# A change to a kernel

A Trainium2 kernel in raw Bass. Each change is traced through the code before it is run; then its result is given, and at the end why.

## The inputs

From the reference program:

~~~python
kernel_name = 'mk_macaron_d1_jaxref_r8_9ac9f4'
~~~

The reference program's inputs, by name, type and shape:

~~~text
L0_attn_hidden_states: float32 [4, 256, 512]
L0_attn_in_proj_w: float32 [18560, 512]
L0_attn_conv_w: float32 [10240, 1, 4]
L0_attn_conv_b: float32 [10240]
L0_attn_dt_bias: float32 [128]
L0_attn_D: float32 [128]
L0_attn_norm_w: float32 [8192]
L0_attn_out_proj_w: float32 [512, 8192]
L0_ffn_base_W: float32 [512, 512]
L0_ffn_router_W: float32 [8, 512]
L0_ffn_lora_A: float32 [8, 512, 16]
L0_ffn_lora_B: float32 [8, 16, 512]
~~~

## The kernel

This version passes the check below. Parts that the changes do not touch are left out, as marked.

~~~python
from contextlib import ExitStack
import concourse.bass as bass
from concourse import mybir
F32 = mybir.dt.float32
F32R = mybir.dt.float32r
ALU = mybir.AluOpType
ACT = mybir.ActivationFunctionType
AX = mybir.AxisListType
P = 128
BATCH, SEQ, HID = 4, 256, 512
TOK = BATCH * SEQ
TT = TOK // P
KT = HID // P
NH, HD = 128, 64
NG = 8
GH = NH // NG
CH = P
TAPS = 4
INTER = NH * HD
XT = INTER // NG // P
WPG = 2 + 2 * XT
HALF = 512
HB = HALF // SEQ
STEPS = 2 * XT
UNITS = 4 + STEPS
OUTS = 16
SUMS = STEPS - 2
QUAD = XT // 2
PAIR = SEQ + CH
NE, RANK = 8, 16
LORA = NE * RANK
LN_EPS = 1e-5
RMS_EPS = 1e-5
DT_MIN, DT_MAX = 0.001, 100.0
MASKED = 1e30
class Chip:
    pass
def place_constants(nc, ctx, m):
    def sb(name, shape, dt=F32):
        return ctx.enter_context(nc.sbuf_tensor(name, shape, dt))
# ... lines 41 to 48 left out
    m.ncs = sb("ncs", [P, TT, NH])
    m.dtt = sb("dtt", [P, TT, NH])
    m.stat = sb("stat", [P, TT, 6])
    m.mv = sb("mv", [P, TT, 2])
    m.bank = [ctx.enter_context(nc.psum_tensor(f"bank{i}", [P, HALF], F32)) for i in range(8)]
class LayerNorm:
    NAMES = ["stats", "mv", "eps", "sqrt", "rstd", "nmr", "xn", "xt", "hhi", "hlo"]
# ... lines 56 to 69 left out
    def root(self, act, h):
        act.wait_ge(self.s["eps"], h + 1)
        r = self.rstd[:, 4 * h:4 * h + 4]
        self.nc.scalar.activation(r, r, ACT.Sqrt).then_inc(self.s["sqrt"], 1)
# ... lines 74 to 107 left out
        first, end = 4 * h, 4 * h + 4
# ... lines 109 to 114 left out
def three_pass(nc, out, w_hi, w_lo, x_hi, x_lo, first, last):
    nc.tensor.matmul(out, w_hi, x_hi, start=first, stop=False)
    nc.tensor.matmul(out, w_hi, x_lo, start=False, stop=False)
    return nc.tensor.matmul(out, w_lo, x_hi, start=False, stop=last)
def semaphores(nc, ctx, prefix, names):
    return {n: ctx.enter_context(nc.semaphore(f"{prefix}_{n}")) for n in names}
def ffn_phase(nc, m, tag, x_dram, out_dram, base_wt, router_wt, lora_a, lora_b, dt_of=None):
    with ExitStack() as ctx:
        def sb(name, shape, dt=F32):
            return ctx.enter_context(nc.sbuf_tensor(f"{tag}_{name}", shape, dt))
# ... lines 125 to 128 left out
        xs = [ctx.enter_context(nc.semaphore(f"{tag}_x{t}")) for t in range(TT)] if x_dram is not None else None
# ... lines 130 to 150 left out
        MID_BANK, LT_BANK, WT_BANK = m.bank[2], m.bank[3], m.bank[5]
        OUT_BANK = (m.bank[4], m.bank[6], m.bank[7])
# ... lines 153 to 423 left out
class DtPart:
    def __init__(self, nc, ctx, m, tag, xn, w_dt, dt_bias, ncs_dram):
        def sb(name, shape, dt=F32):
            return ctx.enter_context(nc.sbuf_tensor(f"dt_{name}", shape, dt))
# ... lines 428 to 437 left out
        self.v, self.a, self.e, self.u, self.ln1p, self.dt, self.ncs = (
            sb(n, [P, 2, HALF]) for n in ("v", "a", "e", "u", "ln1p", "dt", "ncs"))
# ... lines 440 to 458 left out
    def project(self, pe, h):
        nc, m, s = self.nc, self.m, self.s
        pe.wait_ge(s["w_lo"], 1)
        pe.wait_ge(self.ln.s["hlo"], 4 * h + 4)
        at = slice(h * HALF, (h + 1) * HALF)
        for k in range(KT):
            last = three_pass(nc, m.bank[3 - h][:, :], self.w_hi[:, k, :], self.w_lo[:, k, :],
                              m.h_hi[:, k, at], m.h_lo[:, k, at], k == 0, k == KT - 1)
        last.then_inc(s["dt"], 1)
# ... lines 468 to 482 left out
        v, e, u, ln1p, dt, ncs, rest = (a[:, h, :] for a in (self.v, self.e, self.u, self.ln1p, self.dt, self.ncs, self.a))
# ... lines 484 to 522 left out
def mixer_phase(nc, m, w_in, conv_w, conv_b, d_skip, norm_w, w_out, ncs_dram):
    with ExitStack() as ctx:
        def sb(name, shape, dt=F32):
            return ctx.enter_context(nc.sbuf_tensor(f"mx_{name}", shape, dt))
        s = semaphores(nc, ctx, "mx", [
            "mask", "const_in", "const", "proj", "gate", "xt", "y", "cb", "out", "ss",
            "evac", "th", "tg", "decay", "sq", "yhi", "whi", "wohi", "gcopy", "root",
            "tap", "conv", "mix", "xd", "sg", "ysb", "cbt", "gsum", "outsb", "ms", "inv", "wolo",
            "yg", "ylo", "ssum", "wlo", "masked0", "masked1"])
        raw_in = [ctx.enter_context(nc.semaphore(f"mx_raw_in{i}")) for i in range(3)]
        wo_in = [ctx.enter_context(nc.semaphore(f"mx_wo_in{i}")) for i in range(2)]
        cs_in = [ctx.enter_context(nc.semaphore(f"mx_cs_in{i}")) for i in range(2)]
# ... lines 535 to 540 left out
        cw_raw = sb("cw_raw", [P, 2 + XT, TAPS])
        cb_raw = sb("cb_raw", [P, 2 + XT])
        d_raw = sb("d_raw", [P, XT])
        nw = sb("nw", [P, XT])
        cw = sb("cw", [P, 2 + XT, TAPS])
        cb = sb("cb", [P, 2 + XT])
        dh = sb("dh", [P, XT])
        gdt = sb("gdt", [P, TT, GH])
        gncs = sb("gncs", [P, TT, GH])
# ... lines 550 to 552 left out
        xd = sb("xd", [P, 2, HB * 2, 2, HD])
        mix = sb("mix", [P, 2, HB, 2, PAIR])
        cbt = sb("cbt", [P, 2, HB, PAIR])
        mask = sb("mask", [P, CH])
# ... lines 557 to 560 left out
        rms = sb("rms", [P, 2, 4])
        X_BANK, G_BANK, T_BANK, Y_BANK, O_BANK = m.bank[0:2], m.bank[2], m.bank[3], m.bank[4:6], m.bank[6:8]
        B_UNIT, C_UNIT = 0, 1
        def unit_of(u):
            if u < 4:
                return u % 2, u // 2, u % 2
            st = u - 4
            return 2 + 2 * (st // 2), st % 2, 2 + st // 2
        def w_freed(eng, g, w):
            p = w - 3
            if p < 0:
                eng.wait_ge(s["proj"], 1 + UNITS * g)
                eng.wait_ge(s["gate"], 1 + STEPS * g)
            elif p < 2:
                eng.wait_ge(s["proj"], 1 + UNITS * g + p + 3)
            elif p % 2 == 0:
                eng.wait_ge(s["proj"], 1 + UNITS * g + 4 + p)
            else:
                eng.wait_ge(s["gate"], 1 + STEPS * g + p - 1)
        def start_at_one(eng, sems):
            for sem in sems:
                eng.sem_inc(sem, 1)
        block = ctx.enter_context(nc.Block())
        @block.sync
        def _(sp):
            def load_w(g, w):
                if w < 3:
                    sp.wait_ge(s["wlo"], 1 + WPG * g)
                else:
                    sp.wait_ge(s["wlo"], 1 + WPG * g + w - 2)
                sp.dma_start(w_raw[:, w % 3, :, :], w_in[g, w, :, :, :]).then_inc(raw_in[w % 3], 16)
            def load_wo(g, j):
                sp.wait_ge(s["wolo"], 1 + XT * g + max(j - 1, 0))
                sp.dma_start(wo_raw[:, j % 2, :], w_out[g, j, :, :]).then_inc(wo_in[j % 2], 16)
            def load_cs(g, st):
                sp.wait_ge(s["decay"], 1 + STEPS * g + max(st - 1, 0))
                src = ncs_dram[g, st // 2, :, st % 2, :].partition_broadcast(P)
                sp.dma_start(csb[:, st % 2, :, :], src).then_inc(cs_in[st % 2], 16)
            with sp.Fori(0, NG) as g:
                sp.wait_ge(s["wolo"], 1 + XT * g)
                sp.dma_start(cw_raw[:, :, :], conv_w[g, :, :, :]).then_inc(s["const_in"], 16)
                sp.dma_start(cb_raw[:, :], conv_b[g, :, :]).then_inc(s["const_in"], 16)
                sp.dma_start(nw[:, :], norm_w[g, :, :]).then_inc(s["const_in"], 16)
                for hd in range(2):
                    sp.dma_start(d_raw[hd * HD:(hd + 1) * HD, :],
                                 d_skip[g, hd, :].partition_broadcast(HD)).then_inc(s["const_in"], 16)
                for w in range(3):
                    load_w(g, w)
                load_cs(g, 0)
                load_w(g, 3)
                load_wo(g, 0)
                load_cs(g, 1)
                load_w(g, 4)
                for st in range(STEPS):
                    if st + 5 < WPG:
                        load_w(g, st + 5)
                    if st + 2 < STEPS:
                        load_cs(g, st + 2)
                    if st % 2 == 1 and (st + 1) // 2 < XT:
                        load_wo(g, (st + 1) // 2)
        @block.gpsimd
        def _(pool):
            start_at_one(pool, [s["yg"], s["ylo"], s["ssum"], s["wlo"], s["masked1"]])
            nc.gpsimd.memset(mask[:, :], 0.0).then_inc(s["mask"], 1)
            pool.wait_ge(s["mask"], 1)
            nc.gpsimd.affine_select(out=mask[:, :], in_=mask[:, :], compare_op=ALU.is_ge, fill=MASKED, base=0,
                                    pattern=[[1, CH]], channel_multiplier=-1).then_inc(s["mask"], 1)
            pool.wait_ge(s["mask"], 2)
            def split_w(g, w):
                pool.wait_ge(s["whi"], 1 + WPG * g + w + 1)
                nc.gpsimd.tensor_tensor(w_lo[:, w % 3, :, :], w_raw[:, w % 3, :, :],
                                        w_hi[:, w % 3, :, :].bitcast(F32), ALU.subtract).then_inc(s["wlo"], 1)
            def mask_second(g, st):
                i = st % 2
                pool.wait_ge(cs_in[i], 16 * (STEPS // 2 * g + st // 2 + 1))
                pool.wait_ge(s["y"], 1 + STEPS * g + max(st - 1, 0))
                rows = csb[:, i, :, :].rearrange("p h (b l) -> p b h l", b=HB)[:, :, :, CH:SEQ]
                nc.gpsimd.tensor_tensor(mix[:, i, :, :, SEQ:PAIR], rows,
                                        mask[:, :].unsqueeze(1).unsqueeze(1).to_broadcast([P, HB, 2, CH]),
                                        ALU.add).then_inc(s["masked1"], 1)
            def gate_y(g, st):
                pool.wait_ge(s["ysb"], 1 + STEPS * g + st + 1)
                pool.wait_ge(s["sg"], 1 + STEPS * g + st + 1)
                i = st % 2
                nc.gpsimd.tensor_tensor(y[:, i, :], y[:, i, :], sg[:, i, :], ALU.mult).then_inc(s["yg"], 1)
            def split_y(g, st):
                i = st % 2
                pool.wait_ge(s["yhi"], 1 + STEPS * g + st + 1)
                nc.gpsimd.tensor_tensor(m.yg_lo[:, st // 2 % QUAD, i, :], y[:, i, :],
                                        m.yg_hi[:, st // 2 % QUAD, i, :].bitcast(F32),
                                        ALU.subtract).then_inc(s["ylo"], 1)
            def sum_squares(g, st):
                i = st % 2
                pool.wait_ge(s["sq"], 1 + STEPS * g + st + 1)
                if st >= 4:
                    pool.wait_ge(s["ssum"], 1 + SUMS * g + st - 3)
                nc.gpsimd.tensor_tensor(ssum[:, i, :], ssum[:, i, :], sq[:, i, :], ALU.add).then_inc(s["ssum"], 1)
            with pool.Fori(0, NG) as g:
                for w in range(3):
                    split_w(g, w)
                mask_second(g, 0)
                split_w(g, 3)
                for st in range(STEPS + 1):
                    if st >= 1:
                        gate_y(g, st - 1)
                    if st + 1 < STEPS:
                        mask_second(g, st + 1)
                    if st + 4 < WPG:
                        split_w(g, st + 4)
                    if st >= 1:
                        split_y(g, st - 1)
                    if st >= 3:
                        sum_squares(g, st - 1)
        @block.scalar
        def _(act):
            start_at_one(act, [s["evac"], s["th"], s["tg"], s["decay"], s["sq"], s["yhi"], s["whi"], s["wohi"], s["gcopy"], s["root"]])
            def split_w(g, w):
                act.wait_ge(raw_in[w % 3], 16 * (WPG // 3 * g + w // 3 + 1))
                w_freed(act, g, w)
                nc.scalar.activation(w_hi[:, w % 3, :, :], w_raw[:, w % 3, :, :], ACT.Copy).then_inc(s["whi"], 1)
            def split_wo(g, j):
                act.wait_ge(wo_in[j % 2], 16 * (XT // 2 * g + j // 2 + 1))
                act.wait_ge(s["out"], 1 + OUTS * g + (8 if j >= QUAD else 0))
                nc.scalar.activation(wo_hi[:, j % QUAD, :], wo_raw[:, j % 2, :], ACT.Copy,
                                     scale=nw[:, j:j + 1]).then_inc(s["wohi"], 1)
            def evacuate(g, u):
                _, _, c = unit_of(u)
                act.wait_ge(s["proj"], 1 + UNITS * g + u + 1)
                if u < 4:
                    act.wait_ge(s["ysb"], 1 + STEPS * g)
                elif u < 8:
                    act.wait_ge(s["cb"], 1 + 2 * g + (u - 4) // 2 + 1)
                else:
                    act.wait_ge(s["ysb"], 1 + STEPS * g + u - 7)
                nc.scalar.activation(acc[:, u % 4, :, :], X_BANK[u % 2][:, :].rearrange("p (b t) -> p b t", b=HB),
                                     ACT.Identity, bias=cb[:, c:c + 1],
                                     scale=cw[:, c, TAPS - 1:TAPS]).then_inc(s["evac"], 1)
            def tanh_conv(g, u):
                act.wait_ge(s["tap"], 1 + (TAPS - 1) * (UNITS * g + u + 1))
                act.wait_ge(s["conv"], 1 + UNITS * g + max(u - 1, 0))
                nc.scalar.activation(th[:, u % 2, :], acc[:, u % 4, :, :].rearrange("p b t -> p (b t)"),
                                     ACT.Tanh).then_inc(s["th"], 1)
            def decay_from_first(g, st):
                i, j, hf = st % 2, st // 2, st % 2
                act.wait_ge(s["masked0"], 1 + STEPS * g + st + 1)
                act.wait_ge(s["y"], 1 + STEPS * g + max(st - 1, 0))
                for b in range(HB):
                    for hd in range(2):
                        tile, head = 2 * (HB * hf + b), 2 * j + hd
                        nc.scalar.activation(mix[:, i, b, hd, 0:SEQ], csb[:, i, hd, b * SEQ:(b + 1) * SEQ], ACT.Exp,
                                             bias=gncs[:, tile, head:head + 1], scale=-1.0)
            def decay_from_second(g, st):
                i, j, hf = st % 2, st // 2, st % 2
                act.wait_ge(s["masked1"], 1 + STEPS * g + st + 1)
                for b in range(HB):
                    for hd in range(2):
                        tile, head = 2 * (HB * hf + b) + 1, 2 * j + hd
                        last = nc.scalar.activation(mix[:, i, b, hd, SEQ:PAIR], mix[:, i, b, hd, SEQ:PAIR], ACT.Exp,
                                                    bias=gncs[:, tile, head:head + 1], scale=-1.0)
                last.then_inc(s["decay"], 1)
# ... lines 721 to 724 left out
            def round_y(g, st):
                q, i = st // 8, st % 2
                act.wait_ge(s["yg"], 1 + STEPS * g + st + 1)
                act.wait_ge(s["out"], 1 + OUTS * g + (4 * (i + 1) if q else 0))
                nc.scalar.activation(m.yg_hi[:, st // 2 % QUAD, i, :], y[:, i, :], ACT.Copy).then_inc(s["yhi"], 1)
            def square(g, st):
                i = st % 2
                if st < 2:
                    act.wait_ge(s["ss"], 1 + 2 * g)
                else:
                    act.wait_ge(s["ssum"], 1 + SUMS * g + max(st - 3, 0))
                nc.scalar.activation(ssum[:, i, :] if st < 2 else sq[:, i, :], y[:, i, :], ACT.Square).then_inc(s["sq"], 1)
            def keep_quad(g, hf, tiles):
                for t in tiles:
                    n = 4 * hf + t
                    act.wait_ge(s["out"], 1 + OUTS * g + n + 1)
                    act.wait_ge(s["outsb"], 1 + 8 * g)
                    nc.scalar.activation(m.gacc[:, n, :], O_BANK[n % 2][:, :], ACT.Copy).then_inc(s["gcopy"], 1)
            with act.Fori(0, NG) as g:
                for w in range(3):
                    split_w(g, w)
                act.wait_ge(s["const"], 1 + 5 * g + 5)
                evacuate(g, 0)
                decay_from_first(g, 0)
                evacuate(g, 1)
                tanh_conv(g, 0)
                decay_from_second(g, 0)
                evacuate(g, 2)
                tanh_conv(g, 1)
                split_w(g, 3)
                evacuate(g, 3)
                tanh_conv(g, 2)
                evacuate(g, 4)
                tanh_conv(g, 3)
                tanh_conv(g, 4)
                for st in range(STEPS):
                    if st + 1 < STEPS:
                        decay_from_first(g, st + 1)
                    if st + 4 < WPG:
                        split_w(g, st + 4)
                    if st >= 1:
                        round_y(g, st - 1)
                    if st in (8, 9):
                        square(g, st - 1)
                        keep_quad(g, st - 8, range(2))
                        decay_from_second(g, st + 1)
                        keep_quad(g, st - 8, range(2, 4))
                        evacuate(g, st + 5)
                    else:
                        if st + 1 < STEPS:
                            evacuate(g, st + 5)
                        if st >= 1:
                            square(g, st - 1)
                        if st + 1 < STEPS:
                            decay_from_second(g, st + 1)
                    if st in (0, 2, 4, 6):
                        split_wo(g, st // 2)
                    if st in (9, 11, 13, 15):
                        split_wo(g, (st - 1) // 2)
                    tanh_gate(g, st)
                    if st + 1 < STEPS:
                        tanh_conv(g, st + 5)
                round_y(g, STEPS - 1)
                square(g, STEPS - 1)
                for hf in range(2):
                    act.wait_ge(s["ms"], 1 + 2 * g + hf + 1)
                    nc.scalar.activation(rms[:, hf, :], rms[:, hf, :], ACT.Sqrt).then_inc(s["root"], 1)
        @block.vector
        def _(dve):
            start_at_one(dve, [s["const"], s["tap"], s["conv"], s["mix"], s["xd"], s["sg"], s["ysb"], s["cbt"], s["gsum"], s["outsb"], s["ms"], s["inv"],
                               s["wolo"], s["masked0"]])
            dve.wait_ge(s["mask"], 2)
            def taps(g, u, between=()):
                _, _, c = unit_of(u)
                dve.wait_ge(s["evac"], 1 + UNITS * g + u + 1)
                src = X_BANK[u % 2][:, :].rearrange("p (b t) -> p b t", b=HB)
                for k in range(1, TAPS):
                    if k > 1:
                        dve.wait_ge(s["tap"], 1 + (TAPS - 1) * (UNITS * g + u) + k - 1)
                    dst = acc[:, u % 4, :, k:SEQ]
                    nc.vector.scalar_tensor_tensor(dst, src[:, :, 0:SEQ - k], cw[:, c, TAPS - 1 - k:TAPS - k], dst,
                                                   ALU.mult, ALU.add).then_inc(s["tap"], 1)
                    if k <= len(between):
                        between[k - 1]()
            def silu_conv(g, u):
                dve.wait_ge(s["th"], 1 + UNITS * g + u + 1)
                a = acc[:, u % 4, :, :].rearrange("p b t -> p (b t)")
                nc.vector.scalar_tensor_tensor(a, th[:, u % 2, :], 1.0, a, ALU.add, ALU.mult).then_inc(s["conv"], 1)
            def keep_bc(g, hf):
                dve.wait_ge(s["cb"], 1 + 2 * g + hf + 1)
                dve.wait_ge(s["mix"], 1 + STEPS * g)
                banks = Y_BANK if hf == 0 else O_BANK
                for b in range(HB):
                    last = nc.vector.tensor_copy(cbt[:, hf, b, :], banks[b][:, 0:PAIR])
                last.then_inc(s["cbt"], 1)
            def make_mix(g, st):
                i, hf = st % 2, st % 2
                dve.wait_ge(s["decay"], 1 + STEPS * g + st + 1)
                if st < 2:
                    dve.wait_ge(s["cbt"], 1 + 2 * g + st + 1)
                a = mix[:, i, :, :, :]
                nc.vector.tensor_tensor(a, a, cbt[:, hf, :, :].unsqueeze(2).to_broadcast([P, HB, 2, PAIR]),
                                        ALU.mult).then_inc(s["mix"], 1)
            def mask_first(g, st):
                i = st % 2
                dve.wait_ge(cs_in[i], 16 * (STEPS // 2 * g + st // 2 + 1))
                rows = csb[:, i, :, :].rearrange("p h (b l) -> p (h b) l", b=HB)[:, :, 0:CH]
                nc.vector.tensor_tensor(rows, rows, mask[:, :].unsqueeze(1).to_broadcast([P, 2 * HB, CH]),
                                        ALU.add).then_inc(s["masked0"], 1)
# ... lines 834 to 841 left out
            def skip_y(g, st):
                i, j = st % 2, st // 2
                dve.wait_ge(s["y"], 1 + STEPS * g + st + 1)
                dve.wait_ge(s["sq"], 1 + STEPS * g + max(st - 1, 0))
                dve.wait_ge(s["ylo"], 1 + STEPS * g + max(st - 1, 0))
                x = acc[:, st % 4, :, :].rearrange("p b t -> p (b t)")
                nc.vector.scalar_tensor_tensor(y[:, i, :], x, dh[:, j:j + 1], Y_BANK[i][:, :],
                                               ALU.mult, ALU.add).then_inc(s["ysb"], 1)
            def silu_gate(g, st):
                dve.wait_ge(s["tg"], 1 + STEPS * g + st + 1)
                a = sg[:, st % 2, :]
                nc.vector.scalar_tensor_tensor(a, a, 1.0, G_BANK[:, :], ALU.add, ALU.mult).then_inc(s["sg"], 1)
            def split_wo(g, j):
                dve.wait_ge(s["wohi"], 1 + XT * g + j + 1)
                nc.vector.scalar_tensor_tensor(wo_lo[:, j % QUAD, :], wo_raw[:, j % 2, :], nw[:, j:j + 1],
                                               wo_hi[:, j % QUAD, :].bitcast(F32),
                                               ALU.mult, ALU.subtract).then_inc(s["wolo"], 1)
            def rms_of(g, hf):
                dve.wait_ge(s["ss"], 1 + 2 * g + hf + 1)
                dve.wait_ge(s["outsb"], 1 + 8 * g)
                nc.vector.tensor_scalar(rms[:, hf, :], T_BANK[:, 4 * hf:4 * hf + 4], 1.0 / (XT * P), RMS_EPS,
                                        ALU.mult, ALU.add).then_inc(s["ms"], 1)
                dve.wait_ge(s["root"], 1 + 2 * g + hf + 1)
                nc.vector.reciprocal(rms[:, hf, :], rms[:, hf, :]).then_inc(s["inv"], 1)
            def add_group(g, hf):
                dve.wait_ge(s["gcopy"], 1 + 8 * g + 8)
                dve.wait_ge(s["inv"], 1 + 2 * g + hf + 1)
                for t in range(5):
                    n = 4 * hf + t
                    if t < 4:
                        dve.wait_ge(s["out"], 1 + OUTS * g + 8 + n + 1)
                        nc.vector.tensor_tensor(m.gacc[:, n, :], O_BANK[n % 2][:, :], m.gacc[:, n, :],
                                                ALU.add).then_inc(s["gsum"], 1)
                    if t >= 1:
                        dve.wait_ge(s["gsum"], 1 + 8 * g + n)
                        nc.vector.scalar_tensor_tensor(m.res[:, n - 1, :], m.gacc[:, n - 1, :],
                                                       rms[:, hf, t - 1:t], m.res[:, n - 1, :],
                                                       ALU.mult, ALU.add).then_inc(s["outsb"], 1)
            with dve.Fori(0, NG) as g:
                dve.wait_ge(s["const_in"], 80 * g + 80)
                dve.wait_ge(s["evac"], 1 + UNITS * g)
                dve.wait_ge(s["decay"], 1 + STEPS * g)
                nc.vector.tensor_scalar(cw[:, :, :], cw_raw[:, :, :], 0.5, None, ALU.mult).then_inc(s["const"], 1)
                nc.vector.tensor_scalar(cb[:, :], cb_raw[:, :], 0.5, None, ALU.mult).then_inc(s["const"], 1)
                nc.vector.tensor_scalar(dh[:, :], d_raw[:, :], 0.5, None, ALU.mult).then_inc(s["const"], 1)
                nc.vector.tensor_scalar(gdt[:, :, :], m.dtt[:, :, bass.ds(g * GH, GH)], 0.5, None,
                                        ALU.mult).then_inc(s["const"], 1)
                nc.vector.tensor_copy(gncs[:, :, :], m.ncs[:, :, bass.ds(g * GH, GH)]).then_inc(s["const"], 1)
                dve.wait_ge(s["const"], 1 + 5 * g + 5)
                mask_first(g, 0)
                taps(g, 0)
                mask_first(g, 1)
                taps(g, 1)
                silu_conv(g, 0)
                taps(g, 2)
                silu_conv(g, 1)
                taps(g, 3)
                keep_bc(g, 0)
                make_mix(g, 0)
                silu_conv(g, 2)
                taps(g, 4)
                silu_conv(g, 3)
                for st in range(STEPS):
                    if st >= 1:
                        skip_y(g, st - 1)
# ... lines 907 to 909 left out
                    if st >= 1:
                        make_mix(g, st)
                    scale_x(g, st)
                    if st in (2, 4, 6):
                        wo = [lambda: split_wo(g, st // 2 - 1)]
                    elif st == 7:
                        wo = [lambda: split_wo(g, 3)]
                    elif st in (11, 13, 15):
                        wo = [lambda: split_wo(g, (st - 3) // 2)]
                    else:
                        wo = []
                    if st + 2 < STEPS:
                        taps(g, st + 5, [lambda: mask_first(g, st + 2)] + wo)
                    elif st + 1 < STEPS:
                        taps(g, st + 5, wo)
                    else:
                        wo[0]()
                    silu_gate(g, st)
                skip_y(g, STEPS - 1)
                split_wo(g, 7)
                rms_of(g, 0)
                add_group(g, 0)
                rms_of(g, 1)
                add_group(g, 1)
        @block.tensor
        def _(pe):
            start_at_one(pe, [s["proj"], s["gate"], s["xt"], s["y"], s["cb"], s["out"], s["ss"]])
            def project(g, u):
                w, hf, _ = unit_of(u)
                pe.wait_ge(s["wlo"], 1 + WPG * g + w + 1)
                pe.wait_ge(s["tap"], 1 + (TAPS - 1) * (UNITS * g + max(u - 1, 0)))
                at = slice(hf * HALF, (hf + 1) * HALF)
                for k in range(KT):
                    last = three_pass(nc, X_BANK[u % 2][:, :], w_hi[:, w % 3, k, :], w_lo[:, w % 3, k, :],
                                      m.h_hi[:, k, at], m.h_lo[:, k, at], k == 0, k == KT - 1)
                last.then_inc(s["proj"], 1)
            def b_dot_c(g, hf):
                pe.wait_ge(s["conv"], 1 + UNITS * g + 2 * hf + 2)
                if hf == 0:
                    pe.wait_ge(s["ysb"], 1 + STEPS * g)
                else:
                    pe.wait_ge(s["outsb"], 1 + 8 * g)
                banks = Y_BANK if hf == 0 else O_BANK
                for b in range(HB):
                    bb, cc = acc[:, 2 * hf + B_UNIT, b, :], acc[:, 2 * hf + C_UNIT, b, :]
                    nc.tensor.matmul(banks[b][:, 0:SEQ], bb[:, 0:CH], cc, start=True, stop=True)
                    last = nc.tensor.matmul(banks[b][:, SEQ:PAIR], bb[:, CH:SEQ], cc[:, CH:SEQ], start=True, stop=True)
                last.then_inc(s["cb"], 1)
# ... lines 958 to 991 left out
                        last = nc.tensor.matmul(Y_BANK[i][rows, c0 + CH:c0 + SEQ], xd[:, i, 2 * b + 1, hd, :],
                                                mix[:, i, b, hd, SEQ:PAIR], start=False, stop=True)
                last.then_inc(s["y"], 1)
            def project_out(g, q, hf):
                pe.wait_ge(s["ylo"], 1 + STEPS * g + 8 * q + 7 + hf)
                pe.wait_ge(s["wolo"], 1 + XT * g + QUAD * (q + 1))
                for t in range(4):
                    n = 8 * q + 4 * hf + t
                    if n < 2:
                        pe.wait_ge(s["cbt"], 1 + 2 * g + 2)
                    elif n < 10:
                        pe.wait_ge(s["gcopy"], 1 + 8 * g + n - 1)
                    else:
                        pe.wait_ge(s["gsum"], 1 + 8 * g + n - 9)
                    for r in range(QUAD):
                        at = slice(t * P, (t + 1) * P)
                        last = three_pass(nc, O_BANK[n % 2][:, :], m.yg_hi[:, r, hf, at], m.yg_lo[:, r, hf, at],
                                          wo_hi[:, r, :], wo_lo[:, r, :], r == 0, r == QUAD - 1)
                    last.then_inc(s["out"], 1)
            def sum_over_channels(g, hf):
                pe.wait_ge(s["ssum"], 1 + SUMS * g + SUMS - 1 + hf)
                pe.wait_ge(s["xd"], 1 + STEPS * g + STEPS)
                for t in range(4):
                    last = nc.tensor.matmul(T_BANK[:, 4 * hf + t:4 * hf + t + 1], ssum[:, hf, t * P:(t + 1) * P],
                                            m.ones[:, :], start=True, stop=True)
                last.then_inc(s["ss"], 1)
            with pe.Fori(0, NG) as g:
                for u in range(4):
                    project(g, u)
                b_dot_c(g, 0)
                project(g, 4)
                for st in range(STEPS):
                    if st + 1 < STEPS:
                        project(g, st + 5)
                    transpose_x(g, st)
                    if st == 0:
                        b_dot_c(g, 1)
                    project_gate(g, st)
                    mix_tokens(g, st)
                    if st in (7, 8):
                        project_out(g, 0, st - 7)
                for hf in range(2):
                    sum_over_channels(g, hf)
                    project_out(g, 1, hf)
def program(nc, x, w_in, w_dt, conv_w, conv_b, dt_bias, d_skip, norm_w, w_out, base_wt, router_wt, lora_a, lora_b,
            ncs_dram, out):
    m = Chip()
# ... lines 1039 to 1044 left out
def kernel(**inputs):
# ... lines 1046 to 1049 left out
    tiles = a["attn_in_proj_w"].reshape(-1, P, KT, P).transpose(0, 3, 2, 1)
# ... lines 1051 to 1073 left out
    aps = {k: nc.dram_tensor(f"in_{k}", v.shape, mybir.dt.from_np(v.dtype), kind="ExternalInput").ap()
           for k, v in arrays.items()}
    ncs_dram = nc.dram_tensor("cs_rows", (NG, XT, 2, 2, HALF), F32, kind="Internal").ap()
    out = nc.dram_tensor("out", (TOK, HID), F32, kind="ExternalOutput").ap()
# ... lines 1078 to 1081 left out
~~~

## The check

Each version is built for the chip and then run in the instruction-level simulator with its race detector on. The run must end, and the outputs must be finite and agree with the reference within bounds. A version can fail by a data race, a semaphore race, a deadlock, NaN or inf, wrong values, a read of memory that it has not written, or a refusal by the build. The simulator fills memory that was never written with NaN and refuses most reads of bytes that still belong to an earlier tile.

## Change 1, to the kernel above

~~~diff
--- before.py
+++ after.py
@@ -525,7 +525,7 @@
         def sb(name, shape, dt=F32):
             return ctx.enter_context(nc.sbuf_tensor(f"mx_{name}", shape, dt))
         s = semaphores(nc, ctx, "mx", [
-            "mask", "const_in", "const", "proj", "gate", "xt", "y", "cb", "out", "ss",
+            "mask", "const_in", "nw_in", "const", "proj", "gate", "xt", "y", "cb", "out", "ss",
             "evac", "th", "tg", "decay", "sq", "yhi", "whi", "wohi", "gcopy", "root",
             "tap", "conv", "mix", "xd", "sg", "ysb", "cbt", "gsum", "outsb", "ms", "inv", "wolo",
             "yg", "ylo", "ssum", "wlo", "masked0", "masked1"])
@@ -566,10 +566,17 @@
                 return u % 2, u // 2, u % 2
             st = u - 4
             return 2 + 2 * (st // 2), st % 2, 2 + st // 2
+        def first(g):
+            return isinstance(g, int) and g == 0
         def w_freed(eng, g, w):
             p = w - 3
-            if p < 0:
+            if p < 0 and first(g):
+                return
+            if p == -3:
+                eng.wait_ge(s["gate"], 1 + STEPS * g - 2)
+            elif p == -2:
                 eng.wait_ge(s["proj"], 1 + UNITS * g)
+            elif p == -1:
                 eng.wait_ge(s["gate"], 1 + STEPS * g)
             elif p < 2:
                 eng.wait_ge(s["proj"], 1 + UNITS * g + p + 3)
@@ -577,6 +584,13 @@
                 eng.wait_ge(s["proj"], 1 + UNITS * g + 4 + p)
             else:
                 eng.wait_ge(s["gate"], 1 + STEPS * g + p - 1)
+        def step_slot_freed(eng, sem, g, st):
+            if not (first(g) and st == 0):
+                eng.wait_ge(sem, 1 + STEPS * g + st - 1)
+        def loop_groups(eng, group):
+            with eng.Fori(0, NG - 1) as g:
+                group(g, True)
+            group(NG - 1, False)
         def start_at_one(eng, sems):
             for sem in sems:
                 eng.sem_inc(sem, 1)
@@ -584,40 +598,54 @@
         @block.sync
         def _(sp):
             def load_w(g, w):
-                if w < 3:
-                    sp.wait_ge(s["wlo"], 1 + WPG * g)
-                else:
+                if not (first(g) and w < 3):
                     sp.wait_ge(s["wlo"], 1 + WPG * g + w - 2)
                 sp.dma_start(w_raw[:, w % 3, :, :], w_in[g, w, :, :, :]).then_inc(raw_in[w % 3], 16)
             def load_wo(g, j):
                 sp.wait_ge(s["wolo"], 1 + XT * g + max(j - 1, 0))
                 sp.dma_start(wo_raw[:, j % 2, :], w_out[g, j, :, :]).then_inc(wo_in[j % 2], 16)
             def load_cs(g, st):
-                sp.wait_ge(s["decay"], 1 + STEPS * g + max(st - 1, 0))
+                step_slot_freed(sp, s["decay"], g, st)
                 src = ncs_dram[g, st // 2, :, st % 2, :].partition_broadcast(P)
                 sp.dma_start(csb[:, st % 2, :, :], src).then_inc(cs_in[st % 2], 16)
-            with sp.Fori(0, NG) as g:
-                sp.wait_ge(s["wolo"], 1 + XT * g)
+            def load_constants(g):
+                sp.wait_ge(s["const"], 1 + 5 * g)
                 sp.dma_start(cw_raw[:, :, :], conv_w[g, :, :, :]).then_inc(s["const_in"], 16)
                 sp.dma_start(cb_raw[:, :], conv_b[g, :, :]).then_inc(s["const_in"], 16)
-                sp.dma_start(nw[:, :], norm_w[g, :, :]).then_inc(s["const_in"], 16)
                 for hd in range(2):
                     sp.dma_start(d_raw[hd * HD:(hd + 1) * HD, :],
                                  d_skip[g, hd, :].partition_broadcast(HD)).then_inc(s["const_in"], 16)
-                for w in range(3):
-                    load_w(g, w)
-                load_cs(g, 0)
+            def load_norm_w(g):
+                sp.wait_ge(s["wolo"], 1 + XT * g)
+                sp.dma_start(nw[:, :], norm_w[g, :, :]).then_inc(s["nw_in"], 16)
+            def load_late(g):
+                load_norm_w(g)
                 load_w(g, 3)
                 load_wo(g, 0)
-                load_cs(g, 1)
                 load_w(g, 4)
+            for w in range(3):
+                load_w(0, w)
+            load_constants(0)
+            load_cs(0, 0)
+            load_cs(0, 1)
+            load_late(0)
+            def group(g, more):
                 for st in range(STEPS):
                     if st + 5 < WPG:
                         load_w(g, st + 5)
+                    elif more:
+                        load_w(g + 1, st + 5 - WPG)
                     if st + 2 < STEPS:
                         load_cs(g, st + 2)
+                    elif more:
+                        load_cs(g + 1, st + 2 - STEPS)
                     if st % 2 == 1 and (st + 1) // 2 < XT:
                         load_wo(g, (st + 1) // 2)
+                    if st == 10 and more:
+                        load_constants(g + 1)
+                if more:
+                    load_late(g + 1)
+            loop_groups(sp, group)
         @block.gpsimd
         def _(pool):
             start_at_one(pool, [s["yg"], s["ylo"], s["ssum"], s["wlo"], s["masked1"]])
@@ -633,7 +661,7 @@
             def mask_second(g, st):
                 i = st % 2
                 pool.wait_ge(cs_in[i], 16 * (STEPS // 2 * g + st // 2 + 1))
-                pool.wait_ge(s["y"], 1 + STEPS * g + max(st - 1, 0))
+                step_slot_freed(pool, s["y"], g, st)
                 rows = csb[:, i, :, :].rearrange("p h (b l) -> p b h l", b=HB)[:, :, :, CH:SEQ]
                 nc.gpsimd.tensor_tensor(mix[:, i, :, :, SEQ:PAIR], rows,
                                         mask[:, :].unsqueeze(1).unsqueeze(1).to_broadcast([P, HB, 2, CH]),
@@ -655,22 +683,29 @@
                 if st >= 4:
                     pool.wait_ge(s["ssum"], 1 + SUMS * g + st - 3)
                 nc.gpsimd.tensor_tensor(ssum[:, i, :], ssum[:, i, :], sq[:, i, :], ALU.add).then_inc(s["ssum"], 1)
-            with pool.Fori(0, NG) as g:
-                for w in range(3):
-                    split_w(g, w)
-                mask_second(g, 0)
-                split_w(g, 3)
+            for w in range(3):
+                split_w(0, w)
+            mask_second(0, 0)
+            split_w(0, 3)
+            def group(g, more):
                 for st in range(STEPS + 1):
                     if st >= 1:
                         gate_y(g, st - 1)
                     if st + 1 < STEPS:
                         mask_second(g, st + 1)
+                    elif st + 1 == STEPS and more:
+                        mask_second(g + 1, 0)
                     if st + 4 < WPG:
                         split_w(g, st + 4)
+                    elif more:
+                        split_w(g + 1, st + 4 - WPG)
                     if st >= 1:
                         split_y(g, st - 1)
                     if st >= 3:
                         sum_squares(g, st - 1)
+                if more:
+                    split_w(g + 1, 3)
+            loop_groups(pool, group)
         @block.scalar
         def _(act):
             start_at_one(act, [s["evac"], s["th"], s["tg"], s["decay"], s["sq"], s["yhi"], s["whi"], s["wohi"], s["gcopy"], s["root"]])
@@ -680,6 +715,8 @@
                 nc.scalar.activation(w_hi[:, w % 3, :, :], w_raw[:, w % 3, :, :], ACT.Copy).then_inc(s["whi"], 1)
             def split_wo(g, j):
                 act.wait_ge(wo_in[j % 2], 16 * (XT // 2 * g + j // 2 + 1))
+                if j == 0:
+                    act.wait_ge(s["nw_in"], 16 * g + 16)
                 act.wait_ge(s["out"], 1 + OUTS * g + (8 if j >= QUAD else 0))
                 nc.scalar.activation(wo_hi[:, j % QUAD, :], wo_raw[:, j % 2, :], ACT.Copy,
                                      scale=nw[:, j:j + 1]).then_inc(s["wohi"], 1)
@@ -687,7 +724,8 @@
                 _, _, c = unit_of(u)
                 act.wait_ge(s["proj"], 1 + UNITS * g + u + 1)
                 if u < 4:
-                    act.wait_ge(s["ysb"], 1 + STEPS * g)
+                    if not first(g):
+                        act.wait_ge(s["ysb"], 1 + STEPS * g + u - 3)
                 elif u < 8:
                     act.wait_ge(s["cb"], 1 + 2 * g + (u - 4) // 2 + 1)
                 else:
@@ -703,7 +741,7 @@
             def decay_from_first(g, st):
                 i, j, hf = st % 2, st // 2, st % 2
                 act.wait_ge(s["masked0"], 1 + STEPS * g + st + 1)
-                act.wait_ge(s["y"], 1 + STEPS * g + max(st - 1, 0))
+                step_slot_freed(act, s["y"], g, st)
                 for b in range(HB):
                     for hd in range(2):
                         tile, head = 2 * (HB * hf + b), 2 * j + hd
@@ -740,28 +778,38 @@
                     act.wait_ge(s["out"], 1 + OUTS * g + n + 1)
                     act.wait_ge(s["outsb"], 1 + 8 * g)
                     nc.scalar.activation(m.gacc[:, n, :], O_BANK[n % 2][:, :], ACT.Copy).then_inc(s["gcopy"], 1)
-            with act.Fori(0, NG) as g:
-                for w in range(3):
-                    split_w(g, w)
-                act.wait_ge(s["const"], 1 + 5 * g + 5)
-                evacuate(g, 0)
-                decay_from_first(g, 0)
-                evacuate(g, 1)
-                tanh_conv(g, 0)
-                decay_from_second(g, 0)
-                evacuate(g, 2)
-                tanh_conv(g, 1)
-                split_w(g, 3)
-                evacuate(g, 3)
-                tanh_conv(g, 2)
-                evacuate(g, 4)
-                tanh_conv(g, 3)
-                tanh_conv(g, 4)
+            def root(g, hf):
+                act.wait_ge(s["ms"], 1 + 2 * g + hf + 1)
+                nc.scalar.activation(rms[:, hf, :], rms[:, hf, :], ACT.Sqrt).then_inc(s["root"], 1)
+            for w in range(3):
+                split_w(0, w)
+            act.wait_ge(s["const"], 1 + 3)
+            evacuate(0, 0)
+            decay_from_first(0, 0)
+            evacuate(0, 1)
+            tanh_conv(0, 0)
+            decay_from_second(0, 0)
+            evacuate(0, 2)
+            tanh_conv(0, 1)
+            split_w(0, 3)
+            evacuate(0, 3)
+            tanh_conv(0, 2)
+            tanh_conv(0, 3)
+            evacuate(0, 4)
+            tanh_conv(0, 4)
+            def group(g, more):
                 for st in range(STEPS):
-                    if st + 1 < STEPS:
-                        decay_from_first(g, st + 1)
+                    here = st + 1 < STEPS
+                    if here or more:
+                        gn, stn, un = (g, st + 1, st + 5) if here else (g + 1, 0, 0)
+                    if not here and more:
+                        act.wait_ge(s["const"], 1 + 5 * (g + 1) + 3)
+                    if here or more:
+                        decay_from_first(gn, stn)
                     if st + 4 < WPG:
                         split_w(g, st + 4)
+                    elif more:
+                        split_w(g + 1, st + 4 - WPG)
                     if st >= 1:
                         round_y(g, st - 1)
                     if st in (8, 9):
@@ -771,24 +819,37 @@
                         keep_quad(g, st - 8, range(2, 4))
                         evacuate(g, st + 5)
                     else:
-                        if st + 1 < STEPS:
-                            evacuate(g, st + 5)
+                        if here or more:
+                            evacuate(gn, un)
                         if st >= 1:
                             square(g, st - 1)
-                        if st + 1 < STEPS:
-                            decay_from_second(g, st + 1)
+                        if here or more:
+                            decay_from_second(gn, stn)
                     if st in (0, 2, 4, 6):
                         split_wo(g, st // 2)
                     if st in (9, 11, 13, 15):
                         split_wo(g, (st - 1) // 2)
                     tanh_gate(g, st)
-                    if st + 1 < STEPS:
-                        tanh_conv(g, st + 5)
+                    if here or more:
+                        tanh_conv(gn, un)
                 round_y(g, STEPS - 1)
                 square(g, STEPS - 1)
-                for hf in range(2):
-                    act.wait_ge(s["ms"], 1 + 2 * g + hf + 1)
-                    nc.scalar.activation(rms[:, hf, :], rms[:, hf, :], ACT.Sqrt).then_inc(s["root"], 1)
+                if more:
+                    evacuate(g + 1, 1)
+                    split_w(g + 1, 2)
+                    tanh_conv(g + 1, 1)
+                root(g, 0)
+                if more:
+                    evacuate(g + 1, 2)
+                    tanh_conv(g + 1, 2)
+                    evacuate(g + 1, 3)
+                    split_w(g + 1, 3)
+                    tanh_conv(g + 1, 3)
+                root(g, 1)
+                if more:
+                    evacuate(g + 1, 4)
+                    tanh_conv(g + 1, 4)
+            loop_groups(act, group)
         @block.vector
         def _(dve):
             start_at_one(dve, [s["const"], s["tap"], s["conv"], s["mix"], s["xd"], s["sg"], s["ysb"], s["cbt"], s["gsum"], s["outsb"], s["ms"], s["inv"],
@@ -863,6 +924,22 @@
                                         ALU.mult, ALU.add).then_inc(s["ms"], 1)
                 dve.wait_ge(s["root"], 1 + 2 * g + hf + 1)
                 nc.vector.reciprocal(rms[:, hf, :], rms[:, hf, :]).then_inc(s["inv"], 1)
+            def conv_constants(g):
+                dve.wait_ge(s["const_in"], 64 * g + 64)
+                dve.wait_ge(s["evac"], 1 + UNITS * g)
+                dve.wait_ge(s["tap"], 1 + (TAPS - 1) * UNITS * g)
+                dve.wait_ge(s["decay"], 1 + STEPS * g)
+                nc.vector.tensor_scalar(cw[:, :, :], cw_raw[:, :, :], 0.5, None, ALU.mult).then_inc(s["const"], 1)
+                nc.vector.tensor_scalar(cb[:, :], cb_raw[:, :], 0.5, None, ALU.mult).then_inc(s["const"], 1)
+                nc.vector.tensor_copy(gncs[:, :, :], m.ncs[:, :, bass.ds(g * GH, GH)]).then_inc(s["const"], 1)
+                dve.wait_ge(s["const"], 1 + 5 * g + 3)
+            def head_constants(g):
+                dve.wait_ge(s["xd"], 1 + STEPS * g)
+                dve.wait_ge(s["ysb"], 1 + STEPS * g)
+                nc.vector.tensor_scalar(dh[:, :], d_raw[:, :], 0.5, None, ALU.mult).then_inc(s["const"], 1)
+                nc.vector.tensor_scalar(gdt[:, :, :], m.dtt[:, :, bass.ds(g * GH, GH)], 0.5, None,
+                                        ALU.mult).then_inc(s["const"], 1)
+                dve.wait_ge(s["const"], 1 + 5 * g + 5)
             def add_group(g, hf):
                 dve.wait_ge(s["gcopy"], 1 + 8 * g + 8)
                 dve.wait_ge(s["inv"], 1 + 2 * g + hf + 1)
@@ -877,30 +954,22 @@
                         nc.vector.scalar_tensor_tensor(m.res[:, n - 1, :], m.gacc[:, n - 1, :],
                                                        rms[:, hf, t - 1:t], m.res[:, n - 1, :],
                                                        ALU.mult, ALU.add).then_inc(s["outsb"], 1)
-            with dve.Fori(0, NG) as g:
-                dve.wait_ge(s["const_in"], 80 * g + 80)
-                dve.wait_ge(s["evac"], 1 + UNITS * g)
-                dve.wait_ge(s["decay"], 1 + STEPS * g)
-                nc.vector.tensor_scalar(cw[:, :, :], cw_raw[:, :, :], 0.5, None, ALU.mult).then_inc(s["const"], 1)
-                nc.vector.tensor_scalar(cb[:, :], cb_raw[:, :], 0.5, None, ALU.mult).then_inc(s["const"], 1)
-                nc.vector.tensor_scalar(dh[:, :], d_raw[:, :], 0.5, None, ALU.mult).then_inc(s["const"], 1)
-                nc.vector.tensor_scalar(gdt[:, :, :], m.dtt[:, :, bass.ds(g * GH, GH)], 0.5, None,
-                                        ALU.mult).then_inc(s["const"], 1)
-                nc.vector.tensor_copy(gncs[:, :, :], m.ncs[:, :, bass.ds(g * GH, GH)]).then_inc(s["const"], 1)
-                dve.wait_ge(s["const"], 1 + 5 * g + 5)
-                mask_first(g, 0)
-                taps(g, 0)
-                mask_first(g, 1)
-                taps(g, 1)
-                silu_conv(g, 0)
-                taps(g, 2)
-                silu_conv(g, 1)
-                taps(g, 3)
-                keep_bc(g, 0)
-                make_mix(g, 0)
-                silu_conv(g, 2)
-                taps(g, 4)
-                silu_conv(g, 3)
+            conv_constants(0)
+            head_constants(0)
+            mask_first(0, 0)
+            taps(0, 0)
+            mask_first(0, 1)
+            taps(0, 1)
+            silu_conv(0, 0)
+            taps(0, 2)
+            silu_conv(0, 1)
+            taps(0, 3)
+            silu_conv(0, 2)
+            keep_bc(0, 0)
+            make_mix(0, 0)
+            silu_conv(0, 3)
+            taps(0, 4)
+            def group(g, more):
                 for st in range(STEPS):
                     if st >= 1:
                         skip_y(g, st - 1)
@@ -910,34 +979,58 @@
                     if st >= 1:
                         make_mix(g, st)
                     scale_x(g, st)
+                    between = []
+                    if st + 2 < STEPS:
+                        between.append(lambda: mask_first(g, st + 2))
+                    elif more:
+                        between.append(lambda: mask_first(g + 1, st + 2 - STEPS))
                     if st in (2, 4, 6):
-                        wo = [lambda: split_wo(g, st // 2 - 1)]
+                        between.append(lambda: split_wo(g, st // 2 - 1))
                     elif st == 7:
-                        wo = [lambda: split_wo(g, 3)]
+                        between.append(lambda: split_wo(g, 3))
                     elif st in (11, 13, 15):
-                        wo = [lambda: split_wo(g, (st - 3) // 2)]
+                        between.append(lambda: split_wo(g, (st - 3) // 2))
+                    if st + 1 < STEPS:
+                        taps(g, st + 5, between)
+                    elif more:
+                        taps(g + 1, 0, between)
                     else:
-                        wo = []
-                    if st + 2 < STEPS:
-                        taps(g, st + 5, [lambda: mask_first(g, st + 2)] + wo)
-                    elif st + 1 < STEPS:
-                        taps(g, st + 5, wo)
-                    else:
-                        wo[0]()
+                        for work in between:
+                            work()
                     silu_gate(g, st)
+                    if st == STEPS - 2 and more:
+                        conv_constants(g + 1)
+                split_wo(g, 7)
                 skip_y(g, STEPS - 1)
-                split_wo(g, 7)
+                if more:
+                    silu_conv(g + 1, 0)
+                    head_constants(g + 1)
+                    taps(g + 1, 1)
                 rms_of(g, 0)
+                if more:
+                    silu_conv(g + 1, 1)
                 add_group(g, 0)
+                if more:
+                    taps(g + 1, 2)
+                    keep_bc(g + 1, 0)
+                    silu_conv(g + 1, 2)
+                    make_mix(g + 1, 0)
+                    taps(g + 1, 3)
                 rms_of(g, 1)
+                if more:
+                    silu_conv(g + 1, 3)
                 add_group(g, 1)
+                if more:
+                    taps(g + 1, 4)
+            loop_groups(dve, group)
         @block.tensor
         def _(pe):
             start_at_one(pe, [s["proj"], s["gate"], s["xt"], s["y"], s["cb"], s["out"], s["ss"]])
             def project(g, u):
                 w, hf, _ = unit_of(u)
                 pe.wait_ge(s["wlo"], 1 + WPG * g + w + 1)
-                pe.wait_ge(s["tap"], 1 + (TAPS - 1) * (UNITS * g + max(u - 1, 0)))
+                if not (first(g) and u == 0):
+                    pe.wait_ge(s["tap"], 1 + (TAPS - 1) * (UNITS * g + u - 1))
                 at = slice(hf * HALF, (hf + 1) * HALF)
                 for k in range(KT):
                     last = three_pass(nc, X_BANK[u % 2][:, :], w_hi[:, w % 3, k, :], w_lo[:, w % 3, k, :],
@@ -992,10 +1085,10 @@
                         last = nc.tensor.matmul(Y_BANK[i][rows, c0 + CH:c0 + SEQ], xd[:, i, 2 * b + 1, hd, :],
                                                 mix[:, i, b, hd, SEQ:PAIR], start=False, stop=True)
                 last.then_inc(s["y"], 1)
-            def project_out(g, q, hf):
+            def project_out(g, q, hf, tiles=range(4)):
                 pe.wait_ge(s["ylo"], 1 + STEPS * g + 8 * q + 7 + hf)
                 pe.wait_ge(s["wolo"], 1 + XT * g + QUAD * (q + 1))
-                for t in range(4):
+                for t in tiles:
                     n = 8 * q + 4 * hf + t
                     if n < 2:
                         pe.wait_ge(s["cbt"], 1 + 2 * g + 2)
@@ -1015,14 +1108,18 @@
                     last = nc.tensor.matmul(T_BANK[:, 4 * hf + t:4 * hf + t + 1], ssum[:, hf, t * P:(t + 1) * P],
                                             m.ones[:, :], start=True, stop=True)
                 last.then_inc(s["ss"], 1)
-            with pe.Fori(0, NG) as g:
-                for u in range(4):
-                    project(g, u)
-                b_dot_c(g, 0)
-                project(g, 4)
+            project(0, 0)
+            project(0, 1)
+            project(0, 2)
+            project(0, 3)
+            b_dot_c(0, 0)
+            project(0, 4)
+            def group(g, more):
                 for st in range(STEPS):
                     if st + 1 < STEPS:
                         project(g, st + 5)
+                    elif more:
+                        project(g + 1, 0)
                     transpose_x(g, st)
                     if st == 0:
                         b_dot_c(g, 1)
@@ -1030,9 +1127,20 @@
                     mix_tokens(g, st)
                     if st in (7, 8):
                         project_out(g, 0, st - 7)
-                for hf in range(2):
-                    sum_over_channels(g, hf)
-                    project_out(g, 1, hf)
+                if more:
+                    project(g + 1, 1)
+                sum_over_channels(g, 0)
+                project_out(g, 1, 0)
+                if more:
+                    project(g + 1, 2)
+                    b_dot_c(g + 1, 0)
+                    project(g + 1, 3)
+                sum_over_channels(g, 1)
+                project_out(g, 1, 1, range(2))
+                if more:
+                    project(g + 1, 4)
+                project_out(g, 1, 1, range(2, 4))
+            loop_groups(pe, group)
 def program(nc, x, w_in, w_dt, conv_w, conv_b, dt_bias, d_skip, norm_w, w_out, base_wt, router_wt, lora_a, lora_b,
             ncs_dram, out):
     m = Chip()
~~~

### Trace

**Step 1. Hunks, in order.**
- Semaphores: adds `nw_in`.
- `w_freed`: exact counts for `w` 0 to 2; new `first`, `step_slot_freed`, `loop_groups`.
- sync: `load_w`, `load_cs` waits; `load_constants` (four DMAs on `const_in`), `load_norm_w`, `load_late`; group g+1 loads move into group g. Buffers `w_raw`, `csb`, `cw_raw`, `cb_raw`, `d_raw`, `nw`, `wo_raw`.
- gpsimd: `mask_second`, `split_w` for g+1 move into g (`mix`, `w_lo`).
- scalar: `nw_in` wait; `evacuate` wait `u - 3`; `root`; head of g+1 interleaved (`acc`, `th`, `w_hi`, `rms`).
- vector: `conv_constants`, `head_constants`; g+1 head interleaved (`cw`, `cb`, `gncs`, `dh`, `gdt`, `cbt`, `mix`).
- tensor: `project` wait; `project_out` split; g+1 projections and `b_dot_c` moved (`X_BANK`, `Y_BANK`, `O_BANK`, `T_BANK`).

Constants: XT=8, WPG=18, STEPS=16, UNITS=20, OUTS=16, SUMS=14, QUAD=4.

**Step 2. Weight slots.** `load_w(g, w)` waits `wlo` 1+18g+w-2. Split number G raises `wlo` to G+2; slot `w % 3` was last used by 18g+w-3, which gives exactly that value, also for w<3 of g+1. The gpsimd split follows `whi`, so both raw readers are covered.
For `w_hi`: w=0 replaces w=15, gate weights of steps 12 and 13, as the old odd branch shows; gate after step 13 is 1+16g+14 = 1+16(g+1)-2. w=1 replaces w=16, projected until u=19: proj 1+20(g+1). w=2 replaces w=17: gate 1+16(g+1). All three match the new branches. Only integer 0 returns early; group 7 is an integer but not 0.

**Step 3. Constants.** Do four DMAs per group match? 4×16=64, and `conv_constants` waits 64g+64. The next batch starts at st=10 after `const` reaches 1+5(g+1), so all five constants of group g have consumed the raw buffers. `head_constants` follows that wait on the same engine.
`cw` and `cb` are rewritten after evac 1+20(g+1), `tap` 1+60(g+1); `gncs` after decay 1+16(g+1). `dh` and `gdt` wait `ysb` and `xd` at 1+16(g+1). scalar reads only the first three constants and waits +3. The Trainium skill's VectorE page warns that same-engine read-after-write needs a semaphore; both helpers end with a `const` wait.
`nw`: reloaded after `wolo` 1+8(g+1), when vector's split 7 has read it and scalar's split 7 came before through `wohi`. Scalar's `nw_in` 16g+16 at j=0 covers later j, and vector reaches `nw` through `wohi`.

**Step 4. `csb` and `mix` slots.** For S=16g+st, the slot's former step is S-2; its decay or y value is S. `1 + STEPS * g + st - 1` equals S. For (0,1) it is 1, met by `sem_inc`. Readers of `csb`, `mask_first`, `mask_second` and the first decay, precede the decay increment. `mask_second(g+1,0)` and `decay_from_first(g+1,0)` both wait y of step 14, which used slot 0 of `mix`. Counts of `cs_in` remain 16(8g+st//2+1), one load in flight per slot.

**Step 5. `acc`.** `evacuate(g+1,u)` waits `ysb` 1+16(g+1)+u-3. For u=0 this is `skip_y(12)`, reader of `acc[:, 0]`; u=1 gives 13, u=2 gives 14, u=3 gives 15. Slots agree. u=4 waits cb 1 of the group, when `b_dot_c` has read slots 0 and 1.

**Step 6. PSUM.** `project(g+1,0)` waits `tap` 1+3(20(g+1)-1), unit 18's last tap, the previous user of bank 0. u=1 waits unit 19, u=2 unit 0, so scalar's evacuation and vector's taps of a bank precede the next write.
`b_dot_c(g+1,0)` waits all `ysb` of g, so `Y_BANK` is free. `O_BANK`: hf=1 waits `outsb` 1+8(g+1).
Could `sum_over_channels(g,1)` write `T_BANK` while `rms_of(g,0)` reads it? Before it, `project_out(g,1,0)` tile n=10 waits `gsum` 1+8g+1, issued by `add_group(g,0)` after `rms_of(g,0)`, whose root wait proves the read finished. Ordered. The next transpose needs unit 4's convolution, which vector performs after `rms_of(g,1)`; its wait is in left-out lines of transpose_x.

**Step 7. Deadlock at the seam, middle g.** Vector st=14 ends in `conv_constants(g+1)`, needing evac of u=19 and decay 15; scalar does both in its st=14, from project(g,19) and masked1(15) at gpsimd st=14. Gpsimd's `gate_y(13)` needs `skip_y(13)`, early in vector st=14. No circle.
Scalar st=15: const +3, y(14), then `split_w(g+1,1)`, `evacuate(g+1,0)`. project(g+1,0) needs `wlo` of w=0, split at gpsimd st=14 after scalar's st=14 split. masked1 for (g+1,0) comes at gpsimd st=15 before anything needing that scalar decay. `tanh_conv(g+1,0)` needs taps(g+1,0) in vector st=15; between them `mask_first(g+1,1)` needs the st=15 load, after decay 15, and `split_wo(6)` needs scalar st=13. Two entries fit three taps.

**Step 8. After the loop.** Vector: `split_wo(7)`, `skip_y(15)`, silu 0, head constants, taps 1, `rms_of(0)`. Scalar: round, square 15, evacuate 1, split 2, tanh 1, root 0. PE: project 1, sums 0, out tiles 8 to 11. Evacuate 1 needs project 1 and `skip_y(13)`; sums 0 need `sum_squares(14)` at gpsimd st=15. Gpsimd st=16 needs `whi` for w=2, issued before root 0.
Vector silu 1 uses tanh 1, issued before root 0; `add_group(0)` frees tiles 10 and 11. Then project 2, `b_dot_c(0)` with conv 2, project 3; scalar evacuate 2, tanh 2, evacuate 3, split 3, tanh 3, root 1. Vector taps 2, `keep_bc`, silu 2, mix, taps 3 precede `rms_of(1)`, so tanh 3 can finish. Sums 1 need `sum_squares(15)`, gpsimd st=16.
Tiles 12 and 13 need gsum values 1+8g+3 and +4, already there; project 4 needs unit 2's taps; tiles 14 and 15 need the first two sums of `add_group(1)`. Evacuate 4 needs project 4 and cb; taps 4 follow `add_group(1)`; tanh 4 closes. Nothing circles.

**Step 9. Sync and prologue.** `load_late(g+1)` waits vector's `split_wo(7)`, which needs no load still behind it. `split_w(g+1,3)` needs load 3 there, waiting only w=0. In the prologue conv order 0,1,2,3 stays; `keep_bc(0,0)` needs conv 2, present; taps 4 need project 4, which needs unit 2's taps.
The last group, 7, issues no g+1 work; at st=15 `work()` runs `split_wo(6)`, at st=14 the list is empty. Indices reach g+1=7 inside eight groups. Each semaphore keeps one incrementing engine or a DMA stream fully waited before reuse.

**Step 10. Weighing.** No fault was found. The riskiest access is the early `evacuate(g+1,u)` into `acc`, closed by `act.wait_ge(s["ysb"], 1 + STEPS * g + u - 3)`. Remaining doubt lies in left-out waits of transpose_x, scale_x and project_gate. The forecast is a pass.

Verdict before the run: it passes the check (chance of passing: 85 in 100).

### Result

The version passed the check.

## Why change 1 passed

A near version failed with a data race:

~~~text
RaceCondition: Single-core race (core 0)
WRITE(mx_cw) without proper synchronization with prior op READ(mx_cw) which is DVE instruction #321, but this WRITE is only synchronized with DVE instructions through #320.
[cut]
~~~

From that version to this one:

~~~diff
--- before.py
+++ after.py
@@ -928,4 +928,5 @@
                 dve.wait_ge(s["const_in"], 64 * g + 64)
                 dve.wait_ge(s["evac"], 1 + UNITS * g)
+                dve.wait_ge(s["tap"], 1 + (TAPS - 1) * UNITS * g)
                 dve.wait_ge(s["decay"], 1 + STEPS * g)
                 nc.vector.tensor_scalar(cw[:, :, :], cw_raw[:, :, :], 0.5, None, ALU.mult).then_inc(s["const"], 1)
@@ -934,4 +935,6 @@
                 dve.wait_ge(s["const"], 1 + 5 * g + 3)
             def head_constants(g):
+                dve.wait_ge(s["xd"], 1 + STEPS * g)
+                dve.wait_ge(s["ysb"], 1 + STEPS * g)
                 nc.vector.tensor_scalar(dh[:, :], d_raw[:, :], 0.5, None, ALU.mult).then_inc(s["const"], 1)
                 nc.vector.tensor_scalar(gdt[:, :, :], m.dtt[:, :, bass.ds(g * GH, GH)], 0.5, None,
~~~

The easiest place to break is the rewrite of `cw` for group g+1, now issued on vector inside group g. At `st == STEPS - 2`, `taps(g, 19)` reads `cw` as its per-partition scalar, `silu_gate(g, 14)` follows, and `conv_constants(g + 1)` then writes `cw`. The line that keeps it right is `dve.wait_ge(s["tap"], 1 + (TAPS - 1) * UNITS * g)`: called with g+1 it asks for 1+60(g+1), which only the third tap of unit 19 completes.

The near version lacked that line. Its evac wait covers scalar's reads, and its decay wait covers readers of `gncs`; neither proves the last tap done. The message says the write to `mx_cw` is ordered only through DVE #320, while #321, an earlier reader of `mx_cw`, is not covered. These are likely the second and third taps of unit 19, since the third waits on the second. The rule comes from the message: on vector, a write needs a wait or an explicit drain covering an earlier read even on one engine.

Before the change the rewrite stood at the loop head, after `rms_of` and `add_group`, whose later `root` and `gsum` waits cover the old taps. The second added pair, on `xd` and `ysb`, likely guards `gdt` and `dh` alike; no run that lacks only that pair is shown.

The trace in hindsight. The forecast was right. Step 3 decided it: it lists `tap` 1+60(g+1) among the waits before `cw` is rewritten, and `ysb` and `xd` before `dh` and `gdt`, the very lines that the near version lacked. It did not single out the same-engine write-after-read hazard (its skill citation is about read-after-write); step 10 named `evacuate` into `acc` as the riskiest access, while the near run broke at `cw`. In step 3 the claim that scalar reads only the first three constants rests partly on `tanh_gate`, and step 6's last sentence on `transpose_x`; both are left out. For the simulator the pass settles the doubt over `transpose_x`, `scale_x` and `project_gate`; it says nothing about the chip.

To carry over. When a constant's rewrite moves from a loop head to just behind its last reader on the same engine, check for a wait whose count includes that last read, because waits for other engines' readers need not cover it in the race detector.
